# A change to a kernel

A Trainium2 kernel in raw Bass. Each change is traced through the code before it is run; then its result is given, and at the end why.

## The reference

~~~python
import numpy as np
import jax
import jax.numpy as jnp
def _softmax(x, axis=-1):
    return jax.nn.softmax(x, axis=axis)
def _gelu(x):
    return jax.nn.gelu(x, approximate=True)
def _silu(x):
    return jax.nn.silu(x)
def _sigmoid(x):
    return jax.nn.sigmoid(x)
def _layernorm(x, axis=-1, eps=1e-05):
    m = jnp.mean(x, axis=axis, keepdims=True)
    v = jnp.var(x, axis=axis, keepdims=True)
    return (x - m) / jnp.sqrt(v + eps)
def _scatter_add(tgt, idx, src, axis=0):
    return tgt.at[idx].add(src)
def _segment_sum(src, seg, n):
    return jax.ops.segment_sum(src, seg, n)
kernel_name = 'mk_cond_resid_d2_seqx_r4_6b2098'
def setup_inputs(seed: int=0):
    np.random.seed(seed)
    _w = jnp.asarray
    def _rec_inputs():
        import jax
        import jax.numpy as jnp
        _rk = jax.random.key(seed)
        x = -0.0003929 + 0.9999 * jax.random.normal(jax.random.fold_in(_rk, 1), (128, 64, 256), jnp.float32)
        _lenS = 64 - jax.random.randint(jax.random.fold_in(_rk, 7), (128,), 0, max(1, 64 // 4) + 1, jnp.int32)
        _lenS2 = 64 - jax.random.randint(jax.random.fold_in(_rk, 8), (128,), 0, max(1, 64 // 4) + 1, jnp.int32)
        itok_B_0_2 = jax.random.randint(jax.random.fold_in(_rk, 11), (128,), 0, 3, jnp.int32)
        condB_zX = jax.random.uniform(jax.random.fold_in(_rk, 12), (128,), jnp.float32, 0.0, 0.983423)
        condB_zY = jax.random.uniform(jax.random.fold_in(_rk, 13), (128,), jnp.float32, 0.0, 0.979075)
        condB_zR = jax.random.uniform(jax.random.fold_in(_rk, 14), (128,), jnp.float32, 0.0, 0.9968)
        return (x, itok_B_0_2, condB_zX, condB_zY, condB_zR)
    x, itok_B_0_2, condB_zX, condB_zY, condB_zR = _rec_inputs()
    def _L0_cond_setup():
        import jax, jax.numpy as jnp
        import numpy as np
        B, S, D, F, E = (8, 512, 256, 1024, 5)
        def _dense(x, wi_, wo_):
            return jax.nn.relu(x @ wi_) @ wo_
        key = jax.random.key(seed)
        ks = jax.random.split(key, 9)
        sc = 0.02
        return {'hidden_states': jax.random.normal(ks[0], (B, S, D), jnp.float32), 'type_label': jax.random.randint(ks[1], (B,), 0, E, jnp.int32), 'wi': jax.random.normal(ks[2], (E, D, F), jnp.float32) * sc, 'wo': jax.random.normal(ks[3], (E, F, D), jnp.float32) * sc, 'swi': jax.random.normal(ks[4], (2, D, F), jnp.float32) * sc, 'swo': jax.random.normal(ks[5], (2, F, D), jnp.float32) * sc, 'g1': jax.random.normal(ks[6], (3 * D, D), jnp.float32) * sc, 'g2': jax.random.normal(ks[7], (D, 3), jnp.float32) * sc}
    _L0_cond_all = _L0_cond_setup()
    _L0_cond_in = {k: v for k, v in _L0_cond_all.items() if k in ('wi', 'wo', 'swi', 'swo', 'g1', 'g2')}
    del _L0_cond_all
    def _L1_cond_setup():
        import jax, jax.numpy as jnp
        import numpy as np
        key = jax.random.key(seed)
        k1, k2, k3, k4 = jax.random.split(key, 4)
        B, H, W = (64, 256, 256)
        return {'y': jax.random.uniform(k1, (B, H, W), dtype=jnp.float32), 'zX': jax.random.uniform(k2, (B, 1), dtype=jnp.float32), 'zY': jax.random.uniform(k3, (B, 1), dtype=jnp.float32), 'zR': jax.random.uniform(k4, (B, 1), dtype=jnp.float32), 'dx': 1, 'dy': 1}
    _L1_cond_all = _L1_cond_setup()
    _L1_cond_in = {k: v for k, v in _L1_cond_all.items() if k in ()}
    del _L1_cond_all
    return {'x': x, 'itok_B_0_2': itok_B_0_2, 'condB_zX': condB_zX, 'condB_zY': condB_zY, 'condB_zR': condB_zR, 'L0_cond_wi': _L0_cond_in['wi'], 'L0_cond_wo': _L0_cond_in['wo'], 'L0_cond_swi': _L0_cond_in['swi'], 'L0_cond_swo': _L0_cond_in['swo'], 'L0_cond_g1': _L0_cond_in['g1'], 'L0_cond_g2': _L0_cond_in['g2']}
def reference(x, itok_B_0_2, condB_zX, condB_zY, condB_zR, L0_cond_wi, L0_cond_wo, L0_cond_swi, L0_cond_swo, L0_cond_g1, L0_cond_g2):
    import jax
    import jax.numpy as jnp
    def _L0_cond_ref(hidden_states, type_label, wi, wo, swi, swo, g1, g2):
        import jax, jax.numpy as jnp
        import numpy as np
        B, S, D, F, E = (8, 512, 256, 1024, 5)
        def _dense(x, wi_, wo_):
            return jax.nn.relu(x @ wi_) @ wo_
        x = hidden_states
        s0 = _dense(x, swi[0], swo[0])
        s1 = _dense(x, swi[1], swo[1])
        wi_sel = wi[type_label]
        wo_sel = wo[type_label]
        h = jax.nn.relu(jnp.einsum('bsd,bdf->bsf', x, wi_sel))
        eo = jnp.einsum('bsf,bfd->bsd', h, wo_sel)
        gate_in = jnp.concatenate([eo[:, 0], s0[:, 0], s1[:, 0]], axis=-1)
        w = jax.nn.softmax(jax.nn.relu(gate_in @ g1) @ g2, axis=-1)
        w = w[:, :, None, None]
        return eo * w[:, 0] + s0 * w[:, 1] + s1 * w[:, 2]
    def _L1_cond_ref(y, zX, zY, zR, dx, dy):
        import jax, jax.numpy as jnp
        import numpy as np
        yp_x = jnp.pad(y, ((0, 0), (0, 0), (1, 1)), mode='reflect')
        lap_x = (yp_x[:, :, :-2] - 2.0 * y + yp_x[:, :, 2:]) / (dx * dx)
        yp_y = jnp.pad(y, ((0, 0), (1, 1), (0, 0)), mode='reflect')
        lap_y = (yp_y[:, :-2, :] - 2.0 * y + yp_y[:, 2:, :]) / (dy * dy)
        du_dt = zX[:, :, None] * lap_x + zY[:, :, None] * lap_y + zR[:, :, None] * y * (1.0 - y)
        return du_dt
    x = x + _L0_cond_ref(x, itok_B_0_2, L0_cond_wi, L0_cond_wo, L0_cond_swi, L0_cond_swo, L0_cond_g1, L0_cond_g2)
    x = x + _L1_cond_ref(x, condB_zX[:, None], condB_zY[:, None], condB_zR[:, None], 1, 1)
    return x
_drawn_inputs = setup_inputs
def setup_inputs(seed=0):
    import zlib
    import numpy as np
    out = dict(_drawn_inputs(seed))
    spreads = {}
    factors = {'L0_cond_g1': 8.0, 'L0_cond_g2': 8.0}
    for name, (base, spread) in spreads.items():
        noise = np.random.default_rng([zlib.crc32(name.encode()), seed]).standard_normal(out[name].shape)
        drawn = base * np.exp(spread * noise) if base else spread * noise
        out[name] = jnp.asarray(drawn.astype(out[name].dtype))
    for name, factor in factors.items():
        out[name] = (out[name] * factor).astype(out[name].dtype)
    return out
~~~

## The kernel

This version passes the check below. Parts that the changes do not touch are left out, as marked.

~~~python
from contextlib import ExitStack
import concourse.bass as bass
from concourse import mybir
F32 = mybir.dt.float32
F32R = mybir.dt.float32r
I32 = mybir.dt.int32
ALU = mybir.AluOpType
ACT = mybir.ActivationFunctionType
AX_X = mybir.AxisListType.X
NS, S, D, F, E = 128, 64, 256, 1024, 5
NC = F // 128
NBIG, NSMALL = 14, 7
NU = NBIG + NSMALL
NSLOT = 8 * NBIG + 4 * NSMALL
NT = NS // 8
HRING = 3
NH = 4
LAG = 2
ROWS_AT = 3
LAST_ORDER = (0, 3, 1, 2)
PRE, EXP, SH = "pre", "exp", "sh"
PASSES = ([(PRE, i) for i in range(2)] + [(EXP, u) for u in range(NU)] +
          [(SH, 2 * t + b) for t in range(NT) for b in range(2)])
FIRST = 2 + NU
NP = len(PASSES)
CHUNKS = [(n, c) for n in range(NP) for c in range(NC)]
G = len(CHUNKS)
def width(n):
    kind, i = PASSES[n]
    return 128 if kind == PRE else 512 if kind == SH or i < NBIG else 256
def blocks(n):
    return width(n) // 128
def tile_of(n):
    kind, i = PASSES[n]
    return 0 if kind == PRE else 1 + i if kind == EXP else 1 + NU + i // 2
def block_order(n):
    return LAST_ORDER if n == NP - 1 else range(blocks(n))
ACC = {}
for _n in range(NP):
    for _j in block_order(_n):
        ACC[_n, _j] = len(ACC) + 1
def acc_before(n, j):
    return max([ACC[m, j] for m in range(n) if (m, j) in ACC], default=0)
def tile_parts(n, c):
    if n == 0 or n >= NP - 2 or (PASSES[n][0] == SH and PASSES[n][1] % 2 == 0):
        return []
    tile = tile_of(n) + 1
    big = tile <= NBIG or tile > NU
    if c == 4:
        return [(tile, 0 if big else None)]
    return [(tile, 1)] if c == 5 and big else []
T_ORDER = ["counts"]
for _n, _c in CHUNKS:
    if (_n, _c) == (0, ROWS_AT):
# ... lines 55 to 63 left out
        T_ORDER.append("logits")
    if (_n, _c) == (FIRST + 1, 1):
        T_ORDER.append("spread")
T_AT = {key: i + 1 for i, key in enumerate(T_ORDER)}
XT_ORDER = [key for key in T_ORDER if isinstance(key, tuple)]
XT_AT = {key: i + 1 for i, key in enumerate(XT_ORDER)}
LAST_PASS = {tile_of(n): n for n in range(NP)}
def tile_last(tile):
    return (tile, 1) if (tile, 1) in T_AT else (tile, None)
SHARED_CUTS = {(0, 0): (0, 0), (0, 2): (0, 2), (0, 4): (0, 1), (0, 6): (0, 3), (0, 7): (1, 0), (1, 1): (1, 1),
               (1, 2): (1, 2), (1, 3): (1, 3)}
UNIT_CUTS = {(1, 5): [(2, 0)], (1, 6): [(2, 2)], (2, 1): [(2, 1)]}
POOL_CUTS = ((0, 0), (0, 2))
def cuts_at(n, c):
    if (n, c) in SHARED_CUTS:
        return [SHARED_CUTS[n, c]]
    if (n, c) in UNIT_CUTS:
        return UNIT_CUTS[n, c]
    out = []
    if 2 <= n < 1 + NU and c in (2, 3, 5, 6):
        out.append((n + 1, {2: 0, 3: 2, 5: 1, 6: 3}[c]))
    if (n, c) == (2, 2):
        out.append((2, 3))
    return out
CUT_ORDER = [k for n, c in CHUNKS for k in cuts_at(n, c)]
CUT_HI = {k: i + 1 for i, k in enumerate(CUT_ORDER)}
CUT_LO = {k: i + 1 for i, k in enumerate([k for k in CUT_ORDER if k not in POOL_CUTS])}
CUT_LO_POOL = {k: i + 1 for i, k in enumerate(POOL_CUTS)}
def slots_of(u):
    return (8 * u, 8) if u < NBIG else (8 * NBIG + 4 * (u - NBIG), 4)
class Tally:
    def __init__(self, sem):
        self.sem = sem
        self.n = 0
    def up(self, k=1):
        self.n += k
        return self.sem, k
def cond_resid_program(nc, x, itok, zx, zy, zr, wi, wo, swi, swo, g1, g2, out):
    eo_d = nc.dram_tensor("eo_scratch", (NS + NSLOT, S, D), F32, kind="Internal").ap()
    ctx = ExitStack()
    with ctx:
        def sb(name, shape, dt=F32, c=ctx):
            return c.enter_context(nc.sbuf_tensor(name, shape, dt))
        def sem(name):
            return ctx.enter_context(nc.semaphore(name))
        SWH = [sb(f"swh{i}", [128, 2, F], F32R) for i in range(2)]
        SWL = [sb(f"swl{i}", [128, 2, F], F32R) for i in range(2)]
        SWO = [sb(f"swo{i}", [128, NC, 2 * D], F32R) for i in range(2)]
        HH = sb("hh", [128, NH, 512], F32R)
        HL = sb("hl", [128, NH, 512], F32R)
        XH = [sb(f"xh{i}", [128, 2, 512], F32R) for i in range(2)]
        XL = [sb(f"xl{i}", [128, 2, 512], F32R) for i in range(2)]
        XF = sb("xf", [128, 2, 128])
        HF = sb("hf", [128, NH, 128])
        XS = [sb(f"xs{i}", [128, 4, D]) for i in range(2)]
        EO = [sb(f"eo{i}", [128, 4, D]) for i in range(2)]
        ident = sb("ident", [128, 128])
        ltri = sb("ltri", [128, 128])
        ones = sb("ones", [128, 128])
        rowi = sb("rowi", [128, NSLOT])
        b8 = sb("b8", [128, 128])
# ... lines 125 to 144 left out
        WB = sb("wb", [128, 6, NT])
        NZ = sb("nz", [128, NT])
        C2 = sb("c2", [128, NT])
        with ExitStack() as early:
            EWH = [sb(f"ewh{i}", [128, 2, F], F32R, early) for i in range(2)]
            EWL = [sb(f"ewl{i}", [128, 2, F], F32R, early) for i in range(2)]
            EWO = [sb(f"ewo{i}", [128, NC, 2 * D], F32R, early) for i in range(2)]
            RW = [sb(f"rw{i}", [128, 1024], F32, early) for i in range(4)]
        EI = [sb(f"ei{i}", [128, 4, D]) for i in range(2)]
        Y = [sb(f"y{i}", [128, 6, D]) for i in range(2)]
        SS = sb("ss", [128, 4, D])
        QQ = sb("qq", [128, 4, D])
        OT = [sb(f"ot{i}", [128, 4, D]) for i in range(2)]
# ... lines 158 to 163 left out
        hbank = [ctx.enter_context(nc.psum_tensor(f"hbank{i}", [128, 512], F32)) for i in range(HRING)]
        tbank = ctx.enter_context(nc.psum_tensor("tbank", [128, 512], F32))
        acc = [ctx.enter_context(nc.psum_tensor(f"acc{i}", [128, 512], F32)) for i in range(4)]
        h_prod = sem("h_prod")
# ... lines 168 to 173 left out
        t_prod = sem("t_prod")
        t_hi = sem("t_hi")
        t_free = sem("t_free")
        x0_prod = sem("x0_prod")
        x0_done = sem("x0_done")
        w_in = [[sem(f"w_in{i}{p}") for p in range(4)] for i in range(2)]
        u_in = [sem(f"u_in{p}") for p in range(4)]
        w_hi = sem("w_hi")
        w_lo = sem("w_lo")
        w_lo_pool = sem("w_lo_pool")
        x_in = [sem(f"x_in{i}") for i in range(2)]
        eo_out = [sem(f"eo_out{i}") for i in range(2)]
        dve_seq = sem("dve_seq")
        quad = sem("quad")
        gate_exp = sem("gate_exp")
        consts = sem("consts")
        lapx = sem("lapx")
        itok_in = sem("itok_in")
        z_in = sem("z_in")
        g_in = sem("g_in")
        e0_in = sem("e0_in")
        ei_in = [sem(f"ei_in{i}") for i in range(2)]
        halo_in = [sem(f"halo_in{i}") for i in range(2)]
        o_out = [sem(f"o_out{i}") for i in range(2)]
        def col(a):
            return a.rearrange("(p a) -> p a", a=1)
        def weights(n):
            kind, i = PASSES[n]
            if kind == EXP:
                return EWH[i % 2], EWL[i % 2], EWO[i % 2]
            return SWH[i % 2], SWL[i % 2], SWO[i % 2]
        def weight_set(n):
            kind, i = PASSES[n]
            return 2 + i if kind == EXP else i % 2
        def raw(ws, p):
            flat = (QQ, OT[0], EO[1], EO[0])[p][:].rearrange("q j d -> q (j d)") if ws == 1 else RW[p][:]
            return flat.rearrange("q (k f) -> q k f", k=2) if p < 2 else flat.rearrange("q (c d) -> q c d", c=4)
        def cut_parts(ws, p):
            wh, wl, woc = weights(ws)
            if p < 2:
                return wh[:, :, p * 512:(p + 1) * 512], wl[:, :, p * 512:(p + 1) * 512]
            cs = slice((p - 2) * 4, (p - 1) * 4)
            return woc[:, cs, 0:D], woc[:, cs, D:2 * D]
        def cut_done(ws, p):
            return (w_lo_pool, CUT_LO_POOL[ws, p]) if (ws, p) in POOL_CUTS else (w_lo, CUT_LO[ws, p])
        def piece_src(a, b, p):
            return a[:, :, p * 512:(p + 1) * 512] if p < 2 else b[:, (p - 2) * 4:(p - 1) * 4, :]
        def h_free(g):
            n, c = CHUNKS[g]
            if c == NC - 1:
                return acc_done, ACC[n, list(block_order(n))[-1]]
            return h_used, g + 1 - n
        def inner(t):
            return Y[t % 2][:, 1:5, :]
        def out_rows(a, t):
            return a[8 * t:8 * t + 8, :, :].rearrange("b (p j) d -> p b (j d)", j=4)
        x_slot = [0, 0]
        X_VAL = {}
        for tile in range(1 + NU + NT):
            x_slot[tile % 2] += 16 * (slots_of(tile - 1)[1] if 1 <= tile <= NU else 1)
            X_VAL[tile] = x_slot[tile % 2]
        st_slot = [0, 0]
        ST_VAL = {}
# ... lines 237 to 239 left out
        AT = {}
        block = ctx.enter_context(nc.Block())
        @block.vector
        def _(e):
            V = Tally(dve_seq)
            def T(i):
                return tmp[:, i:i + 1]
            e.memset(cols[:, 1:2], 1.0).then_inc(*V.up())
            e.memset(rows6[:, 3:5, 0:1], 0.0).then_inc(*V.up())
            e.wait_ge(consts, 1)
            e.tensor_scalar(pid[:, 1:2], pid[:, 0:1], 7, None, ALU.bitwise_and).then_inc(*V.up())
            e.tensor_scalar(pid[:, 2:3], pid[:, 0:1], 3, None, ALU.logical_shift_right).then_inc(*V.up())
            e.wait_ge(dve_seq, V.n)
            e.tensor_copy(pidf[:], pid[:]).then_inc(*V.up())
# ... lines 254 to 306 left out
            def own_slot():
# ... lines 308 to 314 left out
                e.wait_ge(dve_seq, V.n)
                e.tensor_scalar(msel[:], rowi[:], T(12), None, ALU.is_equal).then_inc(*V.up())
                AT["msel"] = V.n
            def slot_table():
                e.wait_ge(t_prod, T_AT["rows"])
                e.tensor_copy(rowf[:].rearrange("p a n -> p (a n)"), tbank[0:1, 0:2 * NSLOT]).then_inc(*V.up())
                e.tensor_copy(tab[:, 2, :], tbank[0:1, 2 * NSLOT:3 * NSLOT]).then_inc(t_free, 1)
                e.wait_ge(dve_seq, V.n)
                e.tensor_copy(tab[:, 0, :], rowf[:, 0, :]).then_inc(*V.up())
                AT["samples"] = V.n
                e.wait_ge(consts, 7)
                e.scalar_tensor_tensor(rowf[:, 1, :], rowf[:, 1, :], 0.5, outdef[:],
                                       ALU.is_lt, ALU.mult).then_inc(*V.up())
                e.wait_ge(dve_seq, V.n)
                e.tensor_tensor(tab[:, 1, :], rowf[:, 0, :], rowf[:, 1, :], ALU.add).then_inc(*V.up())
                AT["targets"] = V.n
            def tile_low(tile, k):
                hi, lo = XH[tile % 2], XL[tile % 2]
                e.wait_ge(t_hi, XT_AT[tile, k])
                if k is None:
                    e.tensor_tensor(lo[:, :, 0:256], tbank[:].rearrange("p (k n) -> p k n", k=2),
                                    hi[:, :, 0:256].bitcast(F32), ALU.subtract).then_inc(t_free, 1)
                else:
                    e.tensor_tensor(lo[:, k, :], tbank[:], hi[:, k, :].bitcast(F32),
                                    ALU.subtract).then_inc(t_free, 1)
            def gate_masks():
                e.tensor_scalar(mask16[:], rowi[:, 0:NT], pidf[:, 2:3], None, ALU.is_equal).then_inc(*V.up())
                e.tensor_scalar(selb[:], b8[:], pidf[:, 1:2], None, ALU.is_equal).then_inc(*V.up())
                e.wait_ge(z_in, 48)
                e.wait_ge(dve_seq, V.n)
                for a in range(3, 6):
                    e.tensor_scalar(wx[:, a, :], mask16[:], vals[:, a:a + 1], None, ALU.mult).then_inc(*V.up())
            def gate_softmax():
                e.wait_ge(t_prod, T_AT["logits"])
                e.tensor_copy(sm[:, 0:3], tbank[:, 0:3]).then_inc(t_free, 1)
                e.wait_ge(t_free, T_AT["logits"])
                e.tensor_reduce(sm[:, 3:4], sm[:, 0:3], AX_X, ALU.max).then_inc(*V.up())
                e.wait_ge(dve_seq, V.n)
                e.tensor_scalar(sm[:, 4:5], sm[:, 3:4], -1.0, None, ALU.mult).then_inc(*V.up())
                AT["minus max"] = V.n
                e.wait_ge(gate_exp, 1)
# ... lines 356 to 358 left out
                e.wait_ge(dve_seq, V.n)
                e.tensor_scalar(vals[:, 0:3], sm[:, 5:8], sm[:, 9:10], None, ALU.mult).then_inc(*V.up())
                e.wait_ge(dve_seq, V.n)
                for a in range(3):
                    e.tensor_scalar(wx[:, a, :], mask16[:], vals[:, a:a + 1], None, ALU.mult).then_inc(*V.up())
                AT["gates"] = V.n
            def gate_spread():
# ... lines 366 to 410 left out
            def cut_low(ws, p):
                hi, lo = cut_parts(ws, p)
                e.wait_ge(w_hi, CUT_HI[ws, p])
                e.tensor_tensor(lo, raw(ws, p), hi.bitcast(F32), ALU.subtract).then_inc(w_lo, 1)
            def residual(t):
                tile = 1 + NU + t
                e.wait_ge(ei_in[t % 2], 16 * (t // 2 + 1))
                e.wait_ge(x_in[tile % 2], X_VAL[tile])
                e.wait_ge(dve_seq, V.n)
                e.scalar_tensor_tensor(inner(t), EI[t % 2][:], WB[:, 0, t:t + 1], XS[tile % 2][:],
                                       ALU.mult, ALU.add).then_inc(*V.up())
                AT["residual", t] = V.n
            def add_shared(t, b):
                n = FIRST + 2 * t + b
                e.wait_ge(acc_free, ACC[n, 3])
                e.wait_ge(dve_seq, V.n)
                e.tensor_tensor(inner(t), inner(t), EO[b][:], ALU.add).then_inc(*V.up())
                AT["shared", t, b] = V.n
            def lap_x(t):
                y = inner(t)
                e.wait_ge(dve_seq, V.n)
                e.tensor_tensor(SS[:, :, 1:D - 1], y[:, :, 0:D - 2], y[:, :, 2:D], ALU.add).then_inc(*V.up())
                e.tensor_scalar(SS[:, :, 0:D:D - 1], y[:, :, 1:D:D - 3], 2.0, None, ALU.mult).then_inc(*V.up())
            def react(t):
                e.wait_ge(quad, t + 1)
                e.wait_ge(dve_seq, V.n)
                e.tensor_tensor(QQ[:], QQ[:], inner(t), ALU.mult).then_inc(*V.up())
            def add_x(t):
                e.wait_ge(dve_seq, V.n)
                e.scalar_tensor_tensor(QQ[:], SS[:], WB[:, 3, t:t + 1], QQ[:], ALU.mult,
                                       ALU.add).then_inc(*V.up())
            def lap_y(t):
                y = Y[t % 2]
                e.wait_ge(halo_in[t % 2], 64 * (t // 2 + 1))
                e.wait_ge(dve_seq, V.n)
                e.tensor_tensor(SS[:], y[:, 0:4, :], y[:, 2:6, :], ALU.add).then_inc(*V.up())
            def result(t):
                if t >= 2:
                    e.wait_ge(o_out[t % 2], 16 * (t // 2))
                e.wait_ge(dve_seq, V.n)
                e.scalar_tensor_tensor(OT[t % 2][:], SS[:], WB[:, 4, t:t + 1], QQ[:], ALU.mult,
                                       ALU.add).then_inc(*V.up())
                AT["result", t] = V.n
# ... lines 454 to 470 left out
            for g in range(G + LAG):
                n, c = CHUNKS[g] if g < G else (NP, g - G)
                if (n, c) == (0, ROWS_AT):
                    slot_table()
                if g < G:
                    for tile, k in tile_parts(n, c):
                        tile_low(tile, k)
                if (n, c) == (2, 6):
                    e.wait_ge(t_prod, T_AT["gate s"])
                    e.tensor_copy(gT[:, 2:6, :].rearrange("p a n -> p (a n)"), tbank[:]).then_inc(t_free, 1)
                if (n, c) == (FIRST, 3):
                    gate_masks()
                if (n, c) == (FIRST, 6):
                    e.wait_ge(t_prod, T_AT["gate e"])
                    e.tensor_copy(gT[:, 0:2, :].rearrange("p a n -> p (a n)"), tbank[:, 0:256]).then_inc(t_free, 1)
                if (n, c) == (FIRST, 7):
                    e.wait_ge(t_prod, T_AT["hidden"])
                    e.tensor_scalar(z1[:].rearrange("p a n -> p (a n)"), tbank[:, 0:256], 0.0, None,
                                    ALU.max).then_inc(t_free, 1)
                if (n, c) == (FIRST + 1, 0):
                    gate_softmax()
# ... lines 492 to 528 left out
        def _(e):
# ... lines 530 to 537 left out
            def slot_rows():
                e.wait_ge(t_free, T_AT["rows"] - 1)
                e.wait_ge(dve_seq, AT["msel"])
                for a in range(2):
                    e.matmul(tbank[0:1, a * NSLOT:(a + 1) * NSLOT], cols[:, a:a + 1], msel[:], start=True, stop=True)
                e.matmul(tbank[0:1, 2 * NSLOT:3 * NSLOT], cols[:, 2:3], msel[:], start=True,
                         stop=True).then_inc(t_prod, 1)
# ... lines 545 to 557 left out
            def gate_hidden():
                e.wait_ge(t_free, T_AT["hidden"] - 1)
                e.wait_ge(g_in, 32)
                for m in range(2):
                    for k in range(6):
                        i = e.matmul(tbank[:, m * 128:(m + 1) * 128], g1s[:, k, m * 128:(m + 1) * 128], gT[:, k, :],
                                     start=(k == 0), stop=(k == 5))
                i.then_inc(t_prod, 1)
            def first_product(g):
                n, c = CHUNKS[g]
# ... lines 568 to 571 left out
                if PASSES[n][0] == PRE:
# ... lines 573 to 576 left out
                    rw = raw(n, c // 4)
                    cs = slice(c % 4 * 128, (c % 4 + 1) * 128)
                    e.matmul(bank[:, 0:128], rw[:, 0, cs], XF[:, 0, :], start=True, stop=False)
                    e.matmul(bank[:, 0:128], rw[:, 1, cs], XF[:, 1, :], start=False, stop=True).then_inc(h_prod, 1)
                    return
                wh, wl, _ = weights(n)
                xh, xl = XH[tile % 2], XL[tile % 2]
                if c == 0:
                    e.wait_ge(t_free, T_AT[tile_last(tile)])
                if c % 4 == 0:
                    e.wait_ge(*cut_done(weight_set(n), c // 4))
                cs = slice(c * 128, (c + 1) * 128)
                for k in range(2):
                    e.matmul(bank[:, 0:w], wh[:, k, cs], xh[:, k, 0:w], start=(k == 0), stop=False)
                    e.matmul(bank[:, 0:w], wh[:, k, cs], xl[:, k, 0:w], start=False, stop=False)
                    i = e.matmul(bank[:, 0:w], wl[:, k, cs], xh[:, k, 0:w], start=False, stop=(k == 1))
                i.then_inc(h_prod, 1)
            def second_product(g):
                n, c = CHUNKS[g]
                last = c == NC - 1
                e.wait_ge(h_lo, g + 1)
                if PASSES[n][0] == PRE:
                    if c == 0 and n > 0:
                        e.wait_ge(acc_free, acc_before(n, 0))
                    if c % 4 == 0:
                        e.wait_ge(w_in[n][2 + c // 4], 16)
                    e.matmul(acc[0][:, 0:D], HF[:, g % NH, :], raw(n, 2 + c // 4)[:, c % 4, :],
                             start=(c == 0), stop=last).then_inc(acc_done if last else h_used, 1)
                    return
                woc = weights(n)[2]
                if c % 4 == 0:
                    e.wait_ge(*cut_done(weight_set(n), 2 + c // 4))
                order = list(block_order(n))
                for j in order:
                    js = slice(j * 128, (j + 1) * 128)
                    if c == 0 and acc_before(n, j):
                        e.wait_ge(acc_free, acc_before(n, j))
                    e.matmul(acc[j][:, 0:2 * D], HH[:, g % NH, js], woc[:, c, :], start=(c == 0), stop=False)
                    m = e.matmul(acc[j][:, D:2 * D], HL[:, g % NH, js], woc[:, c, 0:D], start=False, stop=last)
                    if last:
                        m.then_inc(acc_done, 1)
                    elif j == order[-1]:
                        m.then_inc(h_used, 1)
            for g in range(G + LAG):
# ... lines 621 to 626 left out
                if (n, c) == (2, 6):
                    e.wait_ge(t_free, T_AT["gate s"] - 1)
                    e.wait_ge(acc_free, ACC[1, 0])
                    for a in range(2):
                        for k in range(2):
                            i = e.transpose(tbank[:, (2 * a + k) * 128:(2 * a + k + 1) * 128],
                                            S01[:, a, k * 128:(k + 1) * 128], ident[:])
                    i.then_inc(t_prod, 1)
                if (n, c) == (FIRST, 6):
                    e.wait_ge(t_free, T_AT["gate e"] - 1)
                    e.wait_ge(e0_in, 16)
                    e.transpose(tbank[:, 0:128], E0[:, 0:128], ident[:])
                    e.transpose(tbank[:, 128:256], E0[:, 128:256], ident[:]).then_inc(t_prod, 1)
                if (n, c) == (FIRST, 7):
                    gate_hidden()
                if (n, c) == (FIRST + 1, 0):
                    e.wait_ge(t_free, T_AT["logits"] - 1)
                    e.matmul(tbank[:, 0:3], z1[:, 0, :], g2s[:, 0, :], start=True, stop=False)
                    e.matmul(tbank[:, 0:3], z1[:, 1, :], g2s[:, 1, :], start=False, stop=True).then_inc(t_prod, 1)
                if (n, c) == (FIRST + 1, 1):
                    e.wait_ge(t_free, T_AT["spread"] - 1)
                    e.wait_ge(dve_seq, AT["gates"])
                    e.matmul(tbank[:, 0:6 * NT], selb[:], wx[:].rearrange("p a t -> p (a t)"), start=True,
                             stop=True).then_inc(t_prod, 1)
                if g < G:
                    first_product(g)
                if g >= LAG:
                    second_product(g - LAG)
        @block.scalar
        def _(e):
            e.dma_start(itk[:], col(itok)).then_inc(itok_in, 16)
            def tile_high(tile, k):
                hi = XH[tile % 2]
                e.wait_ge(t_prod, T_AT[tile, k])
                if tile >= 3:
                    e.wait_ge(h_prod, (LAST_PASS[tile - 2] + 1) * NC)
                if k is None:
                    e.activation(hi[:, :, 0:256], tbank[:].rearrange("p (k n) -> p k n", k=2),
                                 ACT.Copy).then_inc(t_hi, 1)
                else:
                    e.activation(hi[:, k, :], tbank[:], ACT.Copy).then_inc(t_hi, 1)
            def hidden_high(g):
                n, c = CHUNKS[g]
                w = width(n)
                e.wait_ge(h_prod, g + 1)
                if g >= 2 * NC + NH:
                    e.wait_ge(*h_free(g - NH))
                e.activation(HH[:, g % NH, 0:w], hbank[g % HRING][:, 0:w], ACT.Relu).then_inc(h_hi, 1)
            def evacuate(n):
                kind, i = PASSES[n]
                for j in block_order(n):
                    if kind == EXP:
                        if j == 0 and i < 2:
                            e.wait_ge(*cut_done(1, 3 - i))
                        if j == 0 and i >= 2:
                            e.wait_ge(eo_out[i % 2], ST_VAL[i - 2])
                        e.wait_ge(acc_done, ACC[n, j])
                        e.activation(EO[i % 2][:, j, :], acc[j][:, 0:D], ACT.Copy).then_inc(acc_hi, 1)
                        continue
                    t, b = i // 2, i % 2
                    if j == 0 and t == 0:
                        e.wait_ge(eo_out[b], ST_VAL[NU - 1 if (NU - 1) % 2 == b else NU - 2])
                        e.wait_ge(t_free, T_AT["spread"])
                    if j == 0 and t >= 1:
                        e.wait_ge(dve_seq, AT["shared", t - 1, b])
# ... lines 692 to 694 left out
            def cut_high(ws, p):
                if ws < 2:
                    e.wait_ge(w_in[ws][p], 16)
                else:
                    e.wait_ge(u_in[p], 16 * (ws - 1))
                    if ws >= 4:
                        e.wait_ge(acc_done, ACC[ws - 2, blocks(ws - 2) - 1])
                e.activation(cut_parts(ws, p)[0], raw(ws, p), ACT.Copy).then_inc(w_hi, 1)
            def quadratic(t):
                e.wait_ge(dve_seq, AT["shared", t, 1])
                if t == 0:
                    e.wait_ge(dve_seq, AT["wb"])
                if t >= 1:
                    e.wait_ge(dve_seq, AT["result", t - 1])
                e.activation(QQ[:], inner(t), ACT.Identity, scale=NZ[:, t:t + 1], bias=C2[:, t:t + 1]).then_inc(quad, 1)
            for g in range(G + LAG):
                n, c = CHUNKS[g] if g < G else (NP, g - G)
                if g < G:
                    for tile, k in tile_parts(n, c):
                        tile_high(tile, k)
                if (n, c) == (FIRST + 1, 0):
                    e.wait_ge(dve_seq, AT["minus max"])
                    e.activation(sm[:, 5:8], sm[:, 0:3], ACT.Exp, bias=sm[:, 4:5]).then_inc(gate_exp, 1)
                if g < G and PASSES[n][0] != PRE:
                    hidden_high(g)
                if g >= LAG and CHUNKS[g - LAG][1] == NC - 1 and PASSES[CHUNKS[g - LAG][0]][0] != PRE:
                    evacuate(CHUNKS[g - LAG][0])
# ... lines 722 to 733 left out
        def _(e):
            reg = e.alloc_register("expert")
            e.iota(pid[:, 0:1], [[1, 1]], base=0, channel_multiplier=1).then_inc(consts, 1)
            e.memset(ones[:], 1.0).then_inc(consts, 1)
            e.iota(rowi[:], [[1, NSLOT]], base=0, channel_multiplier=0,
                   allow_small_or_imprecise_dtypes=True).then_inc(consts, 1)
            e.wait_ge(consts, 3)
            e.affine_select(out=ltri[:], in_=ones[:], compare_op=ALU.is_ge, fill=0.0, base=-1,
                            pattern=[[1, 128]], channel_multiplier=-1).then_inc(consts, 1)
            e.affine_select(out=ident[:], in_=ones[:], compare_op=ALU.is_equal, fill=0.0, base=0,
                            pattern=[[-1, 128]], channel_multiplier=1).then_inc(consts, 1)
            e.iota(b8[:], [[0, 16], [1, 8]], base=0, channel_multiplier=0,
                   allow_small_or_imprecise_dtypes=True).then_inc(consts, 1)
            e.iota(outdef[:], [[1, NSLOT]], base=NS, channel_multiplier=0,
                   allow_small_or_imprecise_dtypes=True).then_inc(consts, 1)
            def load_unit(u, pieces):
                ws = 2 + u
                e.reg_load(reg, tab[0:1, 2, slots_of(u)[0]:slots_of(u)[0] + 1])
                v = e.snap(reg, min_val=0, max_val=E - 1)
                a = wi[bass.ds(v, 1), :, :].rearrange("a (k p) f -> p (a k) f", p=128)
                b = wo[bass.ds(v, 1), :, :].rearrange("a (c p) d -> p (a c) d", p=128)
                for p in pieces:
                    e.wait_ge(*cut_done(0 if ws == 2 else ws - 1, p))
                    if ws == 2:
                        g = 3 if p in (0, 2) else 7
                        if p < 2:
                            e.wait_ge(h_prod, g + 1)
                        else:
                            e.wait_ge(*h_free(g))
                    e.dma_start(raw(ws, p), piece_src(a, b, p)).then_inc(u_in[p], 16)
            for ws, p in POOL_CUTS:
                hi, lo = cut_parts(ws, p)
                e.wait_ge(w_hi, CUT_HI[ws, p])
                e.tensor_tensor(lo, raw(ws, p), hi.bitcast(F32), ALU.subtract).then_inc(w_lo_pool, 1)
            e.wait_ge(t_free, T_AT["rows"])
            e.wait_ge(dve_seq, AT["samples"])
            load_unit(0, (0, 2, 1))
            load_unit(0, (3,))
            for u in range(1, NU):
                load_unit(u, (0, 2, 1, 3))
            t = NT - 1
            for j in LAST_ORDER:
                y = inner(t)[:, j, :]
                e.wait_ge(dve_seq, AT["last", j])
                e.wait_ge(dve_seq, AT["result", t - 1])
                e.tensor_tensor(SS[:, j, 1:D - 1], y[:, 0:D - 2], y[:, 2:D], ALU.add).then_inc(lapx, 1)
                e.tensor_tensor(SS[:, j, 0:D:D - 1], y[:, 1:D:D - 3], y[:, 1:D:D - 3], ALU.add).then_inc(lapx, 1)
        @block.sync
        def _(e):
            regs = [e.alloc_register(f"sample{k}") for k in range(4)]
            def table_value(row, slot, k, hi):
                e.reg_load(regs[k], tab[0:1, row, slot:slot + 1])
                return e.snap(regs[k], min_val=0, max_val=hi)
            def load_unit_x(u):
                tile = 1 + u
                s0, k = slots_of(u)
                if tile == 2:
                    e.wait_ge(x0_prod, 1)
                if tile >= 3:
                    e.wait_ge(t_prod, T_AT[tile_last(tile - 2)])
                for b in range(k):
                    v = table_value(0, s0 + b, b % 4, NS - 1)
                    e.dma_start(XS[tile % 2][b:128:k, 0:k // 2, :],
                                x[bass.ds(v, 1), :, :].rearrange("a (p j) d -> (a p) j d", p=128 // k)) \
                        .then_inc(x_in[tile % 2], 16)
            def store_unit(u):
                s0, k = slots_of(u)
                n = 2 + u
                e.wait_ge(acc_free, ACC[n, blocks(n) - 1])
                for b in range(k):
                    v = table_value(1, s0 + b, b % 4, NS + NSLOT - 1)
                    e.dma_start(eo_d[bass.ds(v, 1), :, :].rearrange("a (p j) d -> (a p) j d", p=128 // k),
                                EO[u % 2][b:128:k, 0:k // 2, :]).then_inc(eo_out[u % 2], 16)
            def load_tile_x(t):
                tile = 1 + NU + t
                e.wait_ge(t_prod, T_AT[tile_last(tile - 2)])
                if t >= 2:
                    e.wait_ge(dve_seq, AT["residual", t - 2])
                e.dma_start(XS[tile % 2][:].rearrange("p j d -> p (j d)"), out_rows(x, t)).then_inc(x_in[tile % 2], 16)
            def load_tile_eo(t):
                if t >= 2:
                    e.wait_ge(dve_seq, AT["residual", t - 2])
                e.dma_start(EI[t % 2][:].rearrange("p j d -> p (j d)"), out_rows(eo_d, t)).then_inc(ei_in[t % 2], 16)
            def halos(t):
                y = Y[t % 2]
                e.wait_ge(dve_seq, AT["shared", t, 1])
                e.dma_start(y[8:128, 0, :], y[0:120, 4, :]).then_inc(halo_in[t % 2], 16)
                e.dma_start(y[0:120, 5, :], y[8:128, 1, :]).then_inc(halo_in[t % 2], 16)
                e.dma_start(y[0:8, 0, :], y[0:8, 2, :]).then_inc(halo_in[t % 2], 16)
                e.dma_start(y[120:128, 5, :], y[120:128, 3, :]).then_inc(halo_in[t % 2], 16)
            e.dma_start(XS[0][:, 0, :], x[:, 0, :]).then_inc(x_in[0], 16)
            for i in range(2):
                for p in (0, 2, 1, 3):
                    src = piece_src(swi[i].rearrange("(k p) f -> p k f", p=128),
                                    swo[i].rearrange("(c p) d -> p c d", p=128), p)
                    e.dma_start(raw(i, p), src).then_inc(w_in[i][p], 16)
            e.wait_ge(t_free, T_AT["rows"])
            e.wait_ge(dve_seq, AT["samples"])
            load_unit_x(0)
# ... lines 833 to 836 left out
            e.wait_ge(dve_seq, AT["targets"])
            for u in range(NU):
                if u + 2 < NU:
                    load_unit_x(u + 2)
                elif u + 2 == NU:
                    load_tile_x(0)
                if u >= 1:
                    store_unit(u - 1)
            store_unit(NU - 1)
            e.wait_ge(eo_out[0], ST_VAL[NU - 1 if NU % 2 else NU - 2])
            e.wait_ge(eo_out[1], ST_VAL[NU - 2 if NU % 2 else NU - 1])
            e.dma_start(E0[:], eo_d[0:NS, 0, :]).then_inc(e0_in, 16)
            e.dma_start(g1s[:], g1.rearrange("(k p) d -> p k d", p=128)).then_inc(g_in, 16)
            load_tile_eo(0)
            load_tile_x(1)
            load_tile_eo(1)
            for t in range(1, NT):
                halos(t - 1)
                if t + 1 < NT:
                    load_tile_x(t + 1)
                    load_tile_eo(t + 1)
                e.wait_ge(dve_seq, AT["result", t - 1])
                e.dma_start(out_rows(out, t - 1),
                            OT[(t - 1) % 2][:].rearrange("p j d -> p (j d)")).then_inc(o_out[(t - 1) % 2], 16)
            t = NT - 1
            y = Y[t % 2]
            e.wait_ge(dve_seq, AT["last", 3])
            e.dma_start(y[8:128, 0, :], y[0:120, 4, :]).then_inc(halo_in[t % 2], 16)
            e.dma_start(y[0:120, 5, :], y[8:128, 1, :]).then_inc(halo_in[t % 2], 16)
            e.wait_ge(dve_seq, AT["last", 1])
            e.dma_start(y[0:8, 0, :], y[0:8, 2, :]).then_inc(halo_in[t % 2], 16)
            e.wait_ge(dve_seq, AT["last", 2])
            e.dma_start(y[120:128, 5, :], y[120:128, 3, :]).then_inc(halo_in[t % 2], 16)
            for a in range(2):
                e.wait_ge(dve_seq, AT["result", t, a])
                e.dma_start(out_rows(out, t)[:, :, 2 * a * D:(2 * a + 2) * D],
                            OT[t % 2][:, 2 * a:2 * a + 2, :].rearrange("p j d -> p (j d)")).then_inc(o_out[t % 2], 16)
            e.wait_ge(o_out[0], 16 * (NT // 2))
            e.wait_ge(o_out[1], 16 * (NT // 2 + 1))
_INS = ["x", "itok_B_0_2", "condB_zX", "condB_zY", "condB_zR", "L0_cond_wi", "L0_cond_wo", "L0_cond_swi",
        "L0_cond_swo", "L0_cond_g1", "L0_cond_g2"]
def kernel(**inputs):
# ... lines 879 to 883 left out
    for name in _INS:
        a = np.ascontiguousarray(inputs[name])
        arrays[f"in_{name}"] = a
        args.append(nc.dram_tensor(f"in_{name}", a.shape, mybir.dt.from_np(a.dtype), kind="ExternalInput").ap())
    args.append(nc.dram_tensor("out_0", (NS, S, D), F32, kind="ExternalOutput").ap())
# ... lines 889 to 892 left out
~~~

## The check

Each version is built for the chip and then run in the instruction-level simulator with its race detector on. The run must end, and the outputs must be finite and agree with the reference within bounds. A version can fail by a data race, a semaphore race, a deadlock, NaN or inf, wrong values, a read of memory that it has not written, or a refusal by the build. The simulator fills memory that was never written with NaN and refuses most reads of bytes that still belong to an earlier tile.

## Change 1, to the kernel above

~~~diff
--- before.py
+++ after.py
@@ -42,10 +42,10 @@
 def acc_before(n, j):
     return max([ACC[m, j] for m in range(n) if (m, j) in ACC], default=0)
 def tile_parts(n, c):
-    if n == 0 or n >= NP - 2 or (PASSES[n][0] == SH and PASSES[n][1] % 2 == 0):
+    if n == 0 or n >= FIRST - 1:
         return []
     tile = tile_of(n) + 1
-    big = tile <= NBIG or tile > NU
+    big = tile <= NBIG
     if c == 4:
         return [(tile, 0 if big else None)]
     return [(tile, 1)] if c == 5 and big else []
@@ -67,6 +67,13 @@
 T_AT = {key: i + 1 for i, key in enumerate(T_ORDER)}
 XT_ORDER = [key for key in T_ORDER if isinstance(key, tuple)]
 XT_AT = {key: i + 1 for i, key in enumerate(XT_ORDER)}
+def next_tile(n, c):
+    if c != 4 or n < FIRST - 1 or n >= NP - 2:
+        return None
+    if n == FIRST - 1:
+        return 0
+    t, b = PASSES[n][1] // 2, PASSES[n][1] % 2
+    return t + 1 if b == 1 else None
 LAST_PASS = {tile_of(n): n for n in range(NP)}
 def tile_last(tile):
     return (tile, 1) if (tile, 1) in T_AT else (tile, None)
@@ -111,8 +118,8 @@
         SWO = [sb(f"swo{i}", [128, NC, 2 * D], F32R) for i in range(2)]
         HH = sb("hh", [128, NH, 512], F32R)
         HL = sb("hl", [128, NH, 512], F32R)
-        XH = [sb(f"xh{i}", [128, 2, 512], F32R) for i in range(2)]
-        XL = [sb(f"xl{i}", [128, 2, 512], F32R) for i in range(2)]
+        XH = [sb(f"xh{i}", [128, 1024], F32R) for i in range(2)]
+        XL = [sb(f"xl{i}", [128, 1024], F32R) for i in range(2)]
         XF = sb("xf", [128, 2, 128])
         HF = sb("hf", [128, NH, 128])
         XS = [sb(f"xs{i}", [128, 4, D]) for i in range(2)]
@@ -181,6 +188,10 @@
         w_hi = sem("w_hi")
         w_lo = sem("w_lo")
         w_lo_pool = sem("w_lo_pool")
+        xb_in = [sem(f"xb_in{i}") for i in range(2)]
+        xz_done = sem("xz_done")
+        xt_hi = sem("xt_hi")
+        xt_lo = sem("xt_lo")
         x_in = [sem(f"x_in{i}") for i in range(2)]
         eo_out = [sem(f"eo_out{i}") for i in range(2)]
         dve_seq = sem("dve_seq")
@@ -195,6 +206,11 @@
         ei_in = [sem(f"ei_in{i}") for i in range(2)]
         halo_in = [sem(f"halo_in{i}") for i in range(2)]
         o_out = [sem(f"o_out{i}") for i in range(2)]
+        XB, XZ = RW[0:2], RW[2]
+        def unit_cols(a):
+            return a[:].rearrange("p (k n) -> p k n", k=2)
+        def tile_cols(a, k):
+            return a[:].rearrange("p (j k n) -> p j k n", j=4, k=2)[:, :, k, :]
         def col(a):
             return a.rearrange("(p a) -> p a", a=1)
         def weights(n):
@@ -226,7 +242,7 @@
         def inner(t):
             return Y[t % 2][:, 1:5, :]
         def out_rows(a, t):
-            return a[8 * t:8 * t + 8, :, :].rearrange("b (p j) d -> p b (j d)", j=4)
+            return a[8 * t:8 * t + 8, :, :].rearrange("b (p j) d -> (b p) (j d)", j=4)
         x_slot = [0, 0]
         X_VAL = {}
         for tile in range(1 + NU + NT):
@@ -329,7 +345,7 @@
                 e.tensor_tensor(tab[:, 1, :], rowf[:, 0, :], rowf[:, 1, :], ALU.add).then_inc(*V.up())
                 AT["targets"] = V.n
             def tile_low(tile, k):
-                hi, lo = XH[tile % 2], XL[tile % 2]
+                hi, lo = unit_cols(XH[tile % 2]), unit_cols(XL[tile % 2])
                 e.wait_ge(t_hi, XT_AT[tile, k])
                 if k is None:
                     e.tensor_tensor(lo[:, :, 0:256], tbank[:].rearrange("p (k n) -> p k n", k=2),
@@ -337,6 +353,17 @@
                 else:
                     e.tensor_tensor(lo[:, k, :], tbank[:], hi[:, k, :].bitcast(F32),
                                     ALU.subtract).then_inc(t_free, 1)
+            def turn_tile(t):
+                if t == 0:
+                    e.wait_ge(*cut_done(1 + NU, 2))
+                else:
+                    e.wait_ge(xt_lo, t)
+                e.wait_ge(xb_in[t % 2], 256 * (t // 2 + 1))
+                e.transpose(XZ[:], XB[t % 2][:]).then_inc(xz_done, 1)
+            def tile_low_whole(t):
+                tile = 1 + NU + t
+                e.wait_ge(xt_hi, t + 1)
+                e.tensor_tensor(XL[tile % 2][:], XZ[:], XH[tile % 2][:].bitcast(F32), ALU.subtract).then_inc(xt_lo, 1)
             def gate_masks():
                 e.tensor_scalar(mask16[:], rowi[:, 0:NT], pidf[:, 2:3], None, ALU.is_equal).then_inc(*V.up())
                 e.tensor_scalar(selb[:], b8[:], pidf[:, 1:2], None, ALU.is_equal).then_inc(*V.up())
@@ -475,6 +502,10 @@
                 if g < G:
                     for tile, k in tile_parts(n, c):
                         tile_low(tile, k)
+                    if next_tile(n, c) is not None:
+                        turn_tile(next_tile(n, c))
+                    if next_tile(n, c - 1) is not None:
+                        tile_low_whole(next_tile(n, c - 1))
                 if (n, c) == (2, 6):
                     e.wait_ge(t_prod, T_AT["gate s"])
                     e.tensor_copy(gT[:, 2:6, :].rearrange("p a n -> p (a n)"), tbank[:]).then_inc(t_free, 1)
@@ -580,16 +611,23 @@
                     e.matmul(bank[:, 0:128], rw[:, 1, cs], XF[:, 1, :], start=False, stop=True).then_inc(h_prod, 1)
                     return
                 wh, wl, _ = weights(n)
-                xh, xl = XH[tile % 2], XL[tile % 2]
-                if c == 0:
-                    e.wait_ge(t_free, T_AT[tile_last(tile)])
+                if PASSES[n][0] == EXP:
+                    xh, xl = ([unit_cols(a[tile % 2])[:, k, 0:w] for k in range(2)] for a in (XH, XL))
+                    to = bank[:, 0:w]
+                    if c == 0:
+                        e.wait_ge(t_free, T_AT[tile_last(tile)])
+                else:
+                    xh, xl = ([tile_cols(a[tile % 2], k) for k in range(2)] for a in (XH, XL))
+                    to = bank[:].rearrange("p (j n) -> p j n", j=4)
+                    if c == 0:
+                        e.wait_ge(xt_lo, PASSES[n][1] // 2 + 1)
                 if c % 4 == 0:
                     e.wait_ge(*cut_done(weight_set(n), c // 4))
                 cs = slice(c * 128, (c + 1) * 128)
                 for k in range(2):
-                    e.matmul(bank[:, 0:w], wh[:, k, cs], xh[:, k, 0:w], start=(k == 0), stop=False)
-                    e.matmul(bank[:, 0:w], wh[:, k, cs], xl[:, k, 0:w], start=False, stop=False)
-                    i = e.matmul(bank[:, 0:w], wl[:, k, cs], xh[:, k, 0:w], start=False, stop=(k == 1))
+                    e.matmul(to, wh[:, k, cs], xh[k], start=(k == 0), stop=False)
+                    e.matmul(to, wh[:, k, cs], xl[k], start=False, stop=False)
+                    i = e.matmul(to, wl[:, k, cs], xh[k], start=False, stop=(k == 1))
                 i.then_inc(h_prod, 1)
             def second_product(g):
                 n, c = CHUNKS[g]
@@ -656,7 +694,7 @@
         def _(e):
             e.dma_start(itk[:], col(itok)).then_inc(itok_in, 16)
             def tile_high(tile, k):
-                hi = XH[tile % 2]
+                hi = unit_cols(XH[tile % 2])
                 e.wait_ge(t_prod, T_AT[tile, k])
                 if tile >= 3:
                     e.wait_ge(h_prod, (LAST_PASS[tile - 2] + 1) * NC)
@@ -665,6 +703,11 @@
                                  ACT.Copy).then_inc(t_hi, 1)
                 else:
                     e.activation(hi[:, k, :], tbank[:], ACT.Copy).then_inc(t_hi, 1)
+            def tile_high_whole(t):
+                tile = 1 + NU + t
+                e.wait_ge(xz_done, t + 1)
+                e.wait_ge(h_prod, (LAST_PASS[tile - 2] + 1) * NC)
+                e.activation(XH[tile % 2][:], XZ[:], ACT.Copy).then_inc(xt_hi, 1)
             def hidden_high(g):
                 n, c = CHUNKS[g]
                 w = width(n)
@@ -712,6 +755,8 @@
                 if g < G:
                     for tile, k in tile_parts(n, c):
                         tile_high(tile, k)
+                    if next_tile(n, c) is not None:
+                        tile_high_whole(next_tile(n, c))
                 if (n, c) == (FIRST + 1, 0):
                     e.wait_ge(dve_seq, AT["minus max"])
                     e.activation(sm[:, 5:8], sm[:, 0:3], ACT.Exp, bias=sm[:, 4:5]).then_inc(gate_exp, 1)
@@ -742,7 +787,7 @@
                             pattern=[[1, 128]], channel_multiplier=-1).then_inc(consts, 1)
             e.affine_select(out=ident[:], in_=ones[:], compare_op=ALU.is_equal, fill=0.0, base=0,
                             pattern=[[-1, 128]], channel_multiplier=1).then_inc(consts, 1)
-            e.iota(b8[:], [[0, 16], [1, 8]], base=0, channel_multiplier=0,
+            e.iota(b8[:], [[1, 8], [0, 16]], base=0, channel_multiplier=0,
                    allow_small_or_imprecise_dtypes=True).then_inc(consts, 1)
             e.iota(outdef[:], [[1, NSLOT]], base=NS, channel_multiplier=0,
                    allow_small_or_imprecise_dtypes=True).then_inc(consts, 1)
@@ -806,10 +851,24 @@
                                 EO[u % 2][b:128:k, 0:k // 2, :]).then_inc(eo_out[u % 2], 16)
             def load_tile_x(t):
                 tile = 1 + NU + t
-                e.wait_ge(t_prod, T_AT[tile_last(tile - 2)])
-                if t >= 2:
+                if t < 2:
+                    e.wait_ge(t_prod, T_AT[tile_last(tile - 2)])
+                else:
                     e.wait_ge(dve_seq, AT["residual", t - 2])
                 e.dma_start(XS[tile % 2][:].rearrange("p j d -> p (j d)"), out_rows(x, t)).then_inc(x_in[tile % 2], 16)
+            def load_tile_blocks(t):
+                if t == 0:
+                    e.wait_ge(*cut_done(1 + NU, 0))
+                if t == 1:
+                    e.wait_ge(*cut_done(1 + NU, 1))
+                if t >= 2:
+                    e.wait_ge(xz_done, t - 1)
+                to = XB[t % 2][:].rearrange("p (j n) -> p j n", n=128)
+                for q in range(4):
+                    rows = x[8 * t + 2 * q:8 * t + 2 * q + 2, :, :].rearrange("b (m j) (k d) -> (b m) (j k) d", j=4, k=2)
+                    for a in range(4):
+                        e.dma_start(to[32 * a:32 * a + 32, :, 32 * q:32 * q + 32],
+                                    rows[:, :, 32 * a:32 * a + 32]).then_inc(xb_in[t % 2], 16)
             def load_tile_eo(t):
                 if t >= 2:
                     e.wait_ge(dve_seq, AT["residual", t - 2])
@@ -817,10 +876,13 @@
             def halos(t):
                 y = Y[t % 2]
                 e.wait_ge(dve_seq, AT["shared", t, 1])
-                e.dma_start(y[8:128, 0, :], y[0:120, 4, :]).then_inc(halo_in[t % 2], 16)
-                e.dma_start(y[0:120, 5, :], y[8:128, 1, :]).then_inc(halo_in[t % 2], 16)
-                e.dma_start(y[0:8, 0, :], y[0:8, 2, :]).then_inc(halo_in[t % 2], 16)
-                e.dma_start(y[120:128, 5, :], y[120:128, 3, :]).then_inc(halo_in[t % 2], 16)
+                e.dma_start(y[1:128, 0, :], y[0:127, 4, :]).then_inc(halo_in[t % 2], 16)
+                e.dma_start(y[0:127, 5, :], y[1:128, 1, :]).then_inc(halo_in[t % 2], 16)
+            def reflected(t):
+                y = Y[t % 2]
+                e.wait_ge(halo_in[t % 2], 64 * (t // 2) + 32)
+                e.dma_start(y[0:128:16, 0, :], y[0:128:16, 2, :]).then_inc(halo_in[t % 2], 16)
+                e.dma_start(y[15:128:16, 5, :], y[15:128:16, 3, :]).then_inc(halo_in[t % 2], 16)
             e.dma_start(XS[0][:, 0, :], x[:, 0, :]).then_inc(x_in[0], 16)
             for i in range(2):
                 for p in (0, 2, 1, 3):
@@ -840,6 +902,8 @@
                     load_unit_x(u + 2)
                 elif u + 2 == NU:
                     load_tile_x(0)
+                if u == NU - 1:
+                    load_tile_blocks(0)
                 if u >= 1:
                     store_unit(u - 1)
             store_unit(NU - 1)
@@ -849,10 +913,13 @@
             e.dma_start(g1s[:], g1.rearrange("(k p) d -> p k d", p=128)).then_inc(g_in, 16)
             load_tile_eo(0)
             load_tile_x(1)
+            load_tile_blocks(1)
             load_tile_eo(1)
             for t in range(1, NT):
                 halos(t - 1)
+                reflected(t - 1)
                 if t + 1 < NT:
+                    load_tile_blocks(t + 1)
                     load_tile_x(t + 1)
                     load_tile_eo(t + 1)
                 e.wait_ge(dve_seq, AT["result", t - 1])
@@ -861,15 +928,14 @@
             t = NT - 1
             y = Y[t % 2]
             e.wait_ge(dve_seq, AT["last", 3])
-            e.dma_start(y[8:128, 0, :], y[0:120, 4, :]).then_inc(halo_in[t % 2], 16)
-            e.dma_start(y[0:120, 5, :], y[8:128, 1, :]).then_inc(halo_in[t % 2], 16)
+            e.dma_start(y[1:128, 0, :], y[0:127, 4, :]).then_inc(halo_in[t % 2], 16)
+            e.dma_start(y[0:127, 5, :], y[1:128, 1, :]).then_inc(halo_in[t % 2], 16)
             e.wait_ge(dve_seq, AT["last", 1])
-            e.dma_start(y[0:8, 0, :], y[0:8, 2, :]).then_inc(halo_in[t % 2], 16)
             e.wait_ge(dve_seq, AT["last", 2])
-            e.dma_start(y[120:128, 5, :], y[120:128, 3, :]).then_inc(halo_in[t % 2], 16)
+            reflected(t)
             for a in range(2):
                 e.wait_ge(dve_seq, AT["result", t, a])
-                e.dma_start(out_rows(out, t)[:, :, 2 * a * D:(2 * a + 2) * D],
+                e.dma_start(out_rows(out, t)[:, 2 * a * D:(2 * a + 2) * D],
                             OT[t % 2][:, 2 * a:2 * a + 2, :].rearrange("p j d -> p (j d)")).then_inc(o_out[t % 2], 16)
             e.wait_ge(o_out[0], 16 * (NT // 2))
             e.wait_ge(o_out[1], 16 * (NT // 2 + 1))
~~~

### Trace

1. Hunks in order.
- `tile_parts` stops at `n >= FIRST - 1`, so shared tiles leave `tbank`, `T_ORDER` and `XT_ORDER`. `next_tile` is new.
- `XH`, `XL` become flat `[128, 1024]`.
- New semaphores: `xb_in[2]`, `xz_done`, `xt_hi`, `xt_lo`.
- `XB, XZ = RW[0:2], RW[2]`, with views `unit_cols` and `tile_cols`.
- `out_rows` goes from `p b (j d)` to `(b p) (j d)`.
- DVE gains `turn_tile` and `tile_low_whole`; ACT gains `tile_high_whole`.
- `first_product` takes lists and a 3-D `to`.
- `b8` pattern is swapped.
- Sync gains `load_tile_blocks`; `load_tile_x` waits change; halos split into `halos` and `reflected`; the last tile and final stores follow.

2. Constants: NU=21, FIRST=23, NP=55. `next_tile` at n=22, c=4 gives 0. At n=24 (t=0, b=1) it gives 1, at n=38 (t=7, b=1) it gives 8, and at n=52 it gives 15. n=53 and n=54 give None. Each of the 16 tiles comes once, before the pass that starts it (n=23, 25, 39, 53). At c=0 the call `next_tile(n, -1)` gives None.

3. Does anything printed still look up a removed key? `load_tile_x` uses `tile_last(tile - 2)` only for t<2, tiles 20 and 21. Tile 21 comes from n=21 < 22, so both exist as `(tile, None)`. `first_product` uses `tile_last` only for EXP. The code that builds `T_ORDER`, and `transposes`, are left out; the printed DVE and ACT loops iterate `tile_parts`, and nothing more can be said.

4. Is the block load a correct half of a transpose? `rows` has shape [32, 8, 128]: (b m) has strides 16384 = 16·1024, so it merges, and (j k) has strides 256 and 128, so it merges. Each DMA moves [32, 8, 32] into `to[32a.., :, 32q..]`. So XB[32a+i, blk, 32q+r] = x[row group 32q+i, blk, 32a+r]. The Trainium skill's VectorE page says a DVE transpose turns each 32×32 block on its own. That gives XZ[32a+r, blk, 32q+i] = x[32q+i, blk, 32a+r], which is the full 128×128 transpose per blk. The 16 DMAs cover all 128 partitions and 1024 columns, so nothing is unwritten. SBUF to SBUF, both at partition 0; the VectorE page gives SBUF as that path's target but states no dtype rule, which leaves some uncertainty for fp32.

5. Column meaning: blk = 2j+k. `tile_cols` splits as (j k n) and takes k, giving [128, 4, 128] with steps 256 and 1. `to` is the bank as (j n). Hidden column is j·128+p, so `HH[:, .., js]` gives acc[j] with token partition p, matching `inner(t)[p, j]`. The six matmuls keep their start and stop order over a single 2 KiB bank of 512 columns.

6. Partition layout: p = 16b+m now. `b8` = [[1,8],[0,16]] gives i//16, and `selb` compares it with `pid & 7`; `mask16` picks `pid >> 3`. So WB[i, a, t] belongs to sample 8t + i//16, as required. Units keep `b:128:k` and go through `eo_d` by sample, so they are independent of it. `out_rows` is used for x, `eo_d` and out alike; each is [128, 1024], and `[:, 2aD:(2a+2)D]` matches the OT half.

7. Halo values. Partition p slot 0 gets slot 4 of p-1, and slot 5 gets slot 1 of p+1. Partitions 0, 16, ..., 112 need row 1, which is slot 2. Partitions 15, ..., 127 need row 62, which is slot 3. `reflected` does exactly this, and also fills 0 and 127, which `halos` does not write.

8. Do the overlapping writes race? Partition 16 slot 0 is written twice. `reflected` waits `64 * (t // 2) + 32`. For t=0 that is 32, both first DMAs entire, and nothing else is outstanding on that semaphore. For t=2 it is 96: 64 earlier plus 32. For t=15 it is 480 = 448+32. The DMA page asks for the full count, and this is the full count of everything issued so far. The total remains 64 per tile, matching `lap_y`. `last_tile` is left out, so its own wait is not visible.

9. Last tile: the first two DMAs read slots 4 and 1 (j=3, 0). `LAST_ORDER` is (0, 3, 1, 2), so `AT["last", 3]` covers both. `reflected` reads slots 2 and 3 after `AT["last", 1]` and `AT["last", 2]`.

10. Are the RW buffers free? They sit in the early stack at 64 to 80 KiB of it (EWH 16, EWL 16, EWO 32 come before). EI 8, Y 12, SS 4, QQ 4, OT 8 total 36 KiB on top. Lines 158 to 163 would need over 28 KiB more to reach RW; they are left out. In printed code RW's last use is `raw(22, p)`. XB[0] waits `cut_done(22, 0)`, XB[1] waits p=1, XZ waits p=2. Each low cut follows `w_hi`, so both readers and the u_in DMA are done.

11. Reuse hazards. XB[t%2]: `xz_done >= t-1` means `turn_tile(t-2)` finished; for t=2 that is 1. XZ: `turn_tile(t)` waits `xt_lo >= t`, and that low followed `xt_hi`, so both XZ readers are done. XH: ACT waits h_prod (LAST_PASS[tile-2]+1)·8, for t=0 pass 21, so 176; XL's write follows `xt_hi` and inherits it. PE at c=0 waits `xt_lo >= t+1`, which covers XH too. `xb_in`: 16·16 = 256 per tile, 2048 at the end, with the next tile's DMAs only after the wait was passed.

12. XS: for t≥2 the PE reader has gone, so `residual(t-2)` is the only one, and it is waited for. For t<2 the old readers are the unit transposes, waited through `t_prod`. `residual` still waits `x_in`.

13. Deadlock? DVE at (22,4) needs blocks 0. Sync issues them at u=20 after `store_unit(18)` (pass 20) and the cut at (21,2), all earlier in DVE's order. Would the delay of `store_unit(19)` matter? Its slot is next needed by the first shared evacuation, later. Blocks 1 follow `store_unit(20)` (pass 22), and DVE needs them at (24,4). For a middle tile, blocks t+1 follow `halos(t-1)` and result(t-2). In the old code `load_tile_x(t+1)` stood behind these same waits, and DVE's `tile_low` at the same (n,4) needed it through PE and ACT, so these results precede (n,4) in DVE's order. ACT at (n,4) waits for DVE's turn at (n,4), and DVE asks for ACT's copy at (n,5). No cycle.

14. Operand rules: `tile_low_whole` has two SBUF inputs starting at partition 0, the same quadrant. XH and XL are still written as F32R. There are five more semaphores. SBUF size does not grow.

15. Weighing: no fault was followed to a failure. The riskiest new access is XB/XZ over RW, closed by `e.wait_ge(*cut_done(1 + NU, 2))` and its two siblings. What is left is the fp32 DVE transpose's legality and the unseen allocations and `last_tile`. The forecast is a pass.

Verdict before the run: it passes the check (chance of passing: 83 in 100).

### Result

The version passed the check. It also gave the right result on a Trainium2 chip.

## Why change 1 passed

A near version gave wrong values:

~~~text
output 0 (128, 64, 256): relative error 8.673e-02 (under 2e-2 is asked for); farthest at (92, 35, 230): -6.300556659698486 for -8.852717399597168
~~~

From that version to this one (the hunks that bear on the fault; 3 others are left out):

~~~diff
--- before.py
+++ after.py
@@ -243,5 +243,5 @@
             return Y[t % 2][:, 1:5, :]
         def out_rows(a, t):
-            return a[8 * t:8 * t + 8, :, :].rearrange("b (p j) d -> p b (j d)", j=4)
+            return a[8 * t:8 * t + 8, :, :].rearrange("b (p j) d -> (b p) (j d)", j=4)
         x_slot = [0, 0]
         X_VAL = {}
@@ -786,5 +788,5 @@
             e.affine_select(out=ident[:], in_=ones[:], compare_op=ALU.is_equal, fill=0.0, base=0,
                             pattern=[[-1, 128]], channel_multiplier=1).then_inc(consts, 1)
-            e.iota(b8[:], [[0, 16], [1, 8]], base=0, channel_multiplier=0,
+            e.iota(b8[:], [[1, 8], [0, 16]], base=0, channel_multiplier=0,
                    allow_small_or_imprecise_dtypes=True).then_inc(consts, 1)
             e.iota(outdef[:], [[1, NSLOT]], base=NS, channel_multiplier=0,
@@ -876,8 +877,11 @@
                 y = Y[t % 2]
                 e.wait_ge(dve_seq, AT["shared", t, 1])
-                e.dma_start(y[8:128, 0, :], y[0:120, 4, :]).then_inc(halo_in[t % 2], 16)
-                e.dma_start(y[0:120, 5, :], y[8:128, 1, :]).then_inc(halo_in[t % 2], 16)
-                e.dma_start(y[0:8, 0, :], y[0:8, 2, :]).then_inc(halo_in[t % 2], 16)
-                e.dma_start(y[120:128, 5, :], y[120:128, 3, :]).then_inc(halo_in[t % 2], 16)
+                e.dma_start(y[1:128, 0, :], y[0:127, 4, :]).then_inc(halo_in[t % 2], 16)
+                e.dma_start(y[0:127, 5, :], y[1:128, 1, :]).then_inc(halo_in[t % 2], 16)
+            def reflected(t):
+                y = Y[t % 2]
+                e.wait_ge(halo_in[t % 2], 64 * (t // 2) + 32)
+                e.dma_start(y[0:128:16, 0, :], y[0:128:16, 2, :]).then_inc(halo_in[t % 2], 16)
+                e.dma_start(y[15:128:16, 5, :], y[15:128:16, 3, :]).then_inc(halo_in[t % 2], 16)
             e.dma_start(XS[0][:, 0, :], x[:, 0, :]).then_inc(x_in[0], 16)
             for i in range(2):
@@ -914,4 +918,5 @@
             for t in range(1, NT):
                 halos(t - 1)
+                reflected(t - 1)
                 if t + 1 < NT:
                     load_tile_blocks(t + 1)
@@ -924,13 +929,12 @@
             y = Y[t % 2]
             e.wait_ge(dve_seq, AT["last", 3])
-            e.dma_start(y[8:128, 0, :], y[0:120, 4, :]).then_inc(halo_in[t % 2], 16)
-            e.dma_start(y[0:120, 5, :], y[8:128, 1, :]).then_inc(halo_in[t % 2], 16)
+            e.dma_start(y[1:128, 0, :], y[0:127, 4, :]).then_inc(halo_in[t % 2], 16)
+            e.dma_start(y[0:127, 5, :], y[1:128, 1, :]).then_inc(halo_in[t % 2], 16)
             e.wait_ge(dve_seq, AT["last", 1])
-            e.dma_start(y[0:8, 0, :], y[0:8, 2, :]).then_inc(halo_in[t % 2], 16)
             e.wait_ge(dve_seq, AT["last", 2])
-            e.dma_start(y[120:128, 5, :], y[120:128, 3, :]).then_inc(halo_in[t % 2], 16)
+            reflected(t)
             for a in range(2):
                 e.wait_ge(dve_seq, AT["result", t, a])
-                e.dma_start(out_rows(out, t)[:, :, 2 * a * D:(2 * a + 2) * D],
+                e.dma_start(out_rows(out, t)[:, 2 * a * D:(2 * a + 2) * D],
                             OT[t % 2][:, 2 * a:2 * a + 2, :].rearrange("p j d -> p (j d)")).then_inc(o_out[t % 2], 16)
             e.wait_ge(o_out[0], 16 * (NT // 2))
~~~

The riskiest place is partition order. `load_tile_blocks` reads `"b (m j) (k d) -> (b m) (j k) d"`, so shared products come out of PSUM with token partition 16b+m. `add_shared` adds them lane by lane to `inner(t)`, which `residual` fills from `XS` and `EI`. The deciding rule is in the code: both addends must use one order. `out_rows` with `"(b p) (j d)"` keeps it right. The rest must follow: `b8` as `[[1, 8], [0, 16]]`, halos shifted by one partition, `reflected` on every sixteenth partition, and the two-index store slice.

The near version kept `p b (j d)`, partition 8m+b, with matching `b8` and halos, but loaded blocks in the new order. Residual and shared terms then belonged to different tokens, finite but wrong: relative error 8.673e-02. Its farthest element, (92, 35, 230), has t=11, b=4, m=8, j=3. It sits on partition 68, which in 16b+m order is b=4, m=4, row 19, so row 35 received row 19's shared product. That this mismatch explains that element is likely, as the message names only values.

The trace in hindsight. The forecast was right. Steps 4, 5 and 6 decided it: they derive 16b+m from the block load, carry it to `inner(t)` and match `out_rows` and `b8` to it; step 7 does the halos. Step 13 errs in a detail without consequence: `store_unit(19)` reads `EO[1]`, whose next writer is the evacuation of pass 24, the second shared pass, not the first. Step 13 passes over the `halo_in` wait that `reflected(t - 1)` puts before `load_tile_blocks(t + 1)`; that wait depends only on DMAs already issued. The run settles what steps 10 and 15 left open: the fp32 VectorE transpose built and ran, the unseen allocations did no damage, and `last_tile`, left out, fits the new halos. The closing ranks the reuse of `RW` as riskiest, while the near version broke in the order of steps 5 and 6.

To carry over. When a change loads one operand in a new partition order, derive the partition of each token for every tensor added to it lane by lane, then check the per-partition coefficients, halo shifts and stores against that same order.
